# A change to a kernel

A Trainium2 kernel in raw Bass. Each change is traced through the code before it is run; then its result is given, and at the end why.

## The inputs

From the reference program:

~~~python
kernel_name = 'mk_vit_tower_d2_tok_img768_r4_accd10'
~~~

The reference program's inputs, by name, type and shape:

~~~text
x: float32 [4, 3, 224, 224]
L0_tok_conv_w: float32 [192, 3, 4, 4]
L0_tok_conv_b: float32 [192]
L0_tok_k_w: float32 [96, 192]
L0_tok_k_b: float32 [96]
L0_tok_v_w: float32 [96, 192]
L0_tok_v_b: float32 [96]
L0_tok_q_w: float32 [96, 192]
L0_tok_q_b: float32 [96]
L0_tok_proj_w: float32 [192, 96]
L0_tok_proj_b: float32 [192]
L0_attn_Wq: float32 [192, 64]
L0_attn_Wk: float32 [192, 64]
L0_attn_Wv: float32 [192, 192]
L0_attn_Wf: float32 [192, 64]
L0_attn_bf: float32 [64]
L0_attn_Wo: float32 [192, 192]
L0_attn_gamma: float32 [192]
L0_attn_beta: float32 [192]
L0_ffn_w1: float32 [192, 96]
L0_ffn_b1: float32 [96]
L0_ffn_w2: float32 [96, 8]
L0_ffn_b2: float32 [8]
L0_ffn_down_w: float32 [8, 192, 256]
L0_ffn_down_b: float32 [8, 256]
L0_ffn_up_w: float32 [8, 256, 192]
L0_ffn_gamma: float32 [192]
L0_ffn_beta: float32 [192]
L1_attn_w_qkv: float32 [576, 192]
L1_attn_w_proj: float32 [192, 192]
L1_attn_b_proj: float32 [192]
L1_ffn_w_in: float32 [1024, 192]
L1_ffn_g_in: float32 [192]
L1_ffn_w_out: float32 [192, 512]
L1_ffn_g_out: float32 [512]
~~~

## The kernel

This version passes the check below. Parts that the changes do not touch are left out, as marked.

~~~python
from contextlib import ExitStack
import concourse.bass as bass
from concourse import mybir
F32 = mybir.dt.float32
F32R = mybir.dt.float32r
BF16 = mybir.dt.bfloat16
U32 = mybir.dt.uint32
I32 = mybir.dt.int32
ACT = mybir.ActivationFunctionType
ALU = mybir.AluOpType
AX = mybir.AxisListType
B = 4
TOK = 3136
D = 192
KC = 96
T = 112
# ... lines 17 to 55 left out
def mixer_phase(nc, ins, h, bns, eye, held):
    with ExitStack() as ctx:
        sb, ps, sem = allocator(nc, ctx, held)
        conv = sb("conv", [KC, 2, X1])
        wqkv = sb("wqkv", [KC, 3, 2, 96])
# ... lines 61 to 95 left out
        w_in = sem("w_in")
# ... lines 97 to 134 left out
        def _(sp):
            sp.dma_start(conv[:], ins["conv"]).then_inc(w_in, 16)
            sp.dma_start(wqkv[:], ins["wqkv"]).then_inc(w_in, 16)
            sp.dma_start(bqkv[:], ins["bqkv"]).then_inc(w_in, 16)
            sp.dma_start(projT[:], ins["projT"]).then_inc(w_in, 16)
            sp.dma_start(projb[:], ins["projb"]).then_inc(w_in, 16)
            sp.dma_start(e48[:], ins["e48"]).then_inc(w_in, 16)
            sp.dma_start(eye[:], ins["eye"]).then_inc(w_in, 16)
# ... lines 143 to 239 left out
        def _(pe):
            pe.wait_ge(w_in, 16 * 7)
# ... lines 242 to 389 left out
        def _(dve):
            dve.wait_ge(w_in, 16 * 7)
# ... lines 392 to 536 left out
def attend_route_phase(nc, ins, h, bns, mean, rstd, minus, eye, held, gate, slot, shift, tile_e, tile_r, down,
# ... lines 538 to 542 left out
    with ExitStack() as ctx:
# ... lines 544 to 548 left out
        wo = sb("wo", [KC, 2, D])
        betb = sb("betb", [KC, 2, T])
        brow = sb("brow2", [T, D])
        gam = sb("gam", [KC, 2])
        bet = sb("bet", [KC, 2])
        sgn = sb("sgn", [128, 1])
        mask = sb("mask", [T, T])
        ones = sb("ones_scan", [128, CH])
# ... lines 557 to 578 left out
        nT = sb("nT2", [KC, 2, CH])
        w1 = sb("w1_3", [KC, 2, KC])
        b1 = sb("b1_3", [KC, 1])
        w2 = sb("w2_3", [KC + 1, E])
        earlier = sb("before3", [T, T], F32R)
        all_rows = sb("ones3", [T, T], F32R)
        number = sb("number3", [T, E])
        before = sb("before_in3", [T, T])
# ... lines 587 to 592 left out
        xrT = sb("xrT3", [KC, 2, CH])
        r1 = sb("r1", [KC + 1, CH])
# ... lines 595 to 598 left out
        both = sb("both3", [T, TPC, 1])
# ... lines 600 to 619 left out
        pqk = ps("pqk2", [128, 512])
        pff = ps("pff2", [128, 512])
        pvo = ps("pvo2", [T, 2, 512])
        pat = ps("pat2", [T, 512])
        pst = ps("pst2", [128, 512])
        prt = pat[0:KC, 0:CH]
        plg = pat[:, CH:CH + TPC * E]
        prk = pat[:, 0:(TPC + 1) * E]
        names = ("w_in", "w_ready", "brow_mm", "minus_out", "xn_ready", "xtr_mm", "xn_half", "xH_out", "xL_out", "wx_in", "wx_high", "wx_low", "qk_mm", "ff_mm", "v_mm",
# ... lines 629 to 631 left out
        S = {n: sem(f"{n}_2") for n in names}
        route_names = ("w_in", "w_ready", "down_in", "high", "split", "cleared", "ranks_ready", "stat_out", "agg_out", "veps_out", "rstd_out", "off_out",
# ... lines 634 to 642 left out
        def _(sp):
            sp.dma_start(wx[:], ins["wx"]).then_inc(S["wx_in"], 16)
            for dst, name in ((bff, "bff"), (gam, "gam2"),
                              (bet, "bet2"), (sgn, "sgn"), (mask, "mask")):
                sp.dma_start(dst[:], ins[name]).then_inc(S["w_in"], 16)
            sp.dma_start(wo[:], ins["wo2"]).then_inc(S["w_in"], 16)
            for dst, name in ((w1[:], "w1"), (b1[:], "b1"), (w2[:], "w2"), (before[:], "before"),
                              (number[:], "number"), (region[:], "region"), (steps[:], "steps")):
                sp.dma_start(dst, ins[name]).then_inc(R["w_in"], 16)
            for half in range(2):
                sp.dma_start(down[:, :, 2 + half, :].bitcast(F32), ins["down"][:, half]).then_inc(down_in[half], 16)
            sp.wait_ge(R["w_ready"], 2)
# ... lines 655 to 663 left out
            sp.wait_ge(R["filled"], 16 * (2 * E - 1))
        @block.gpsimd
        def _(pool):
            for n, (buf, value) in enumerate(((ones[:], 1.0), (eps5[:], 1e-5), (mhalf[:], -0.5),
                                              (vt[:, :, D:V1], 1.0), (qt[M:128], 0.0), (kt[M:128], 0.0),
                                              (ktok[:, :, M:128], 0.0))):
                nc.gpsimd.memset(buf, value).then_inc(S["w_ready"], 1)
                pool.wait_ge(S["w_ready"], n + 1)
            for n, (buf, value) in enumerate(((r1[KC:KC + 1], 1.0), (zero[:], 0.0))):
                nc.gpsimd.memset(buf, value).then_inc(R["w_ready"], 1)
                pool.wait_ge(R["w_ready"], n + 1)
            def factor(g):
                if g:
                    pool.wait_ge(S["rst_out"], g)
                pool.wait_ge(S["agg_out"], g + 1)
                nc.gpsimd.tensor_tensor(veps[:], agg[:, :, 1], eps5[:], ALU.add).then_inc(S["poolc"], 1)
                pool.wait_ge(S["poolc"], g + 1)
                nc.gpsimd.tensor_tensor(rst[:], veps[:], mhalf[:], ALU.pow).then_inc(S["rst_out"], 1)
            def factor_route(r):
                if r:
                    pool.wait_ge(R["rstd_out"], r)
                pool.wait_ge(R["agg_out"], r + 1)
                nc.gpsimd.tensor_tensor(veps3[:], agg3[:, :, 1], eps5[:], ALU.add).then_inc(R["veps_out"], 1)
                pool.wait_ge(R["veps_out"], r + 1)
                nc.gpsimd.tensor_tensor(rstd[:, r * TPC:(r + 1) * TPC], veps3[:], mhalf[:], ALU.pow).then_inc(
                    R["rstd_out"], 1)
            def scatter(r, tiles):
                if 0 in tiles:
                    pool.wait_ge(R["idx_out"], r + 1)
                for q in tiles:
                    for k in range(2):
                        nc.gpsimd.indirect_dma_start(
                            rows_in, bass.IndirectOffsetOnAxis(ap=idx[r % G3][:, 2 * q + k:2 * q + k + 1], axis=0),
                            xr[r % G3][:, q, :], None).then_inc(scattered[r % G3], 16)
            for g in range(NC + 4):
                if here(g - 4):
                    scatter(g - 4, (0, 1))
                if here(g - 1):
                    factor(g - 1)
                if here(g - 4):
                    scatter(g - 4, (2, 3))
                if here(g - 1):
                    factor_route(g - 1)
                if g == NC + 2:
                    pool.wait_ge(R["high"], 2)
                    nc.gpsimd.memset(down[64:128, :, 3, :].bitcast(F32), 0.0).then_inc(R["cleared"], 1)
                    pool.wait_ge(R["cleared"], 1)
            pool.wait_ge(R["split"], 2)
            for i in range(G3):
# ... lines 713 to 728 stand in the diff
                    pe.wait_ge(R["rT_out"], g - 2)
                for q in range(TPC):
                    for c in range(2):
                        mm = pe.transpose(ptr[:, c, q * T:(q + 1) * T], xn[g % 2][:, q, c * 128:(c + 1) * 128],
                                          eye[0:T, 0:T])
                mm.then_inc(S["xtr_mm"], 1)
            def project(g):
                pe.wait_ge(S["xL_out"], g + 1)
                if g == 0:
                    pe.wait_ge(S["wx_low"], 1)
                for dst, cols, done in ((pff, slice(128, 256), "ff_mm"), (pqk, slice(0, 128), "qk_mm")):
                    steps_ = ((wxh[:, 0, cols], xh[:, 0, :]), (wxh[:, 0, cols], xl[:]), (wxl[:, 0, cols], xh[:, 0, :]),
                              (wxh[:, 1, cols], xh[:, 1, :]), (wxl[:, 1, cols], xh[:, 1, :]))
                    for n, (w, x) in enumerate(steps_):
                        mm = pe.matmul(dst[:, 0:CH], w, x, start=(n == 0), stop=(n == 4))
                    mm.then_inc(S[done], 1)
            def values(g):
                if g:
                    pe.wait_ge(S["hh_out"], g)
                wh, wl = wxh[:, :, 256:256 + D], wxl[:, :, 256:256 + D]
                for q in range(TPC):
                    ts = slice(q * T, (q + 1) * T)
                    steps_ = ((xh[:, 0, ts], wh[:, 0]), (xh[:, 0, ts], wl[:, 0]), (xl[:, ts], wh[:, 0]),
                              (xh[:, 1, ts], wh[:, 1]), (xh[:, 1, ts], wl[:, 1]))
                    for n, (x, w) in enumerate(steps_):
                        mm = pe.matmul(pvo[:, q // 2, (q % 2) * VS:(q % 2) * VS + D], x, w,
                                       start=(n == 0), stop=(n == 4), skip_group_check=True)
                    if q % 2 == 1:
                        mm.then_inc(S["v_mm"], 1)
            def weights(g):
                pe.wait_ge(S["qk_out"], g + 1)
                for q in range(TPC):
                    mm = pe.matmul(pat[:, q * T:(q + 1) * T], kt[:, q * T:(q + 1) * T], qt[:, q * T:(q + 1) * T],
                                   start=True, stop=True)
                mm.then_inc(S["at_mm"], 1)
                for q in range(TPC):
                    mm = pe.transpose(pff[0:T, q * 128:(q + 1) * 128], kt[:, q * T:(q + 1) * T], eye[:])
                mm.then_inc(S["ktr_mm"], 1)
            def attend(g, tiles):
                reset = g % CPI == 0
                if 0 in tiles:
                    if g:
                        pe.wait_ge(S["h_half"], g)
                    pe.wait_ge(S["v_out"], 2 * g + 2)
                    pe.wait_ge(S["ktok_out"], g + 1)
                    pe.wait_ge(S["at_out"], g + 1)
                elif g:
                    pe.wait_ge(S["h_out"], g)
                for q in tiles:
                    if g or q:
                        pe.wait_ge(S["snap_out"], g * TPC + q)
                    num = pvo[:, q // 2, (q % 2) * VS:(q % 2) * VS + V1]
                    pe.matmul(pst[:, 0:V1], ktok[:, q, :], vt[:, q, :], start=(reset and q == 0), stop=True,
                              skip_group_check=True).then_inc(S["st_mm"], 1)
                    mm = pe.matmul(num, at[:, q, :], vt[:, q, :], start=True, stop=(reset and q == 0),
                                   skip_group_check=True)
                    if not (reset and q == 0):
                        mm = pe.matmul(num, qt[:, q * T:(q + 1) * T], snap[:, q, :], start=False, stop=True,
                                       skip_group_check=True)
                if TPC - 1 in tiles:
                    mm.then_inc(S["num_mm"], 1)
            def transpose_n(g):
                pe.wait_ge(S["hh_out"], g + 1)
                for q in range(TPC):
                    for c in range(2):
                        mm = pe.transpose(ptr[0:KC, c, q * T:(q + 1) * T], hh[:, q, c * KC:(c + 1) * KC], eye[0:T, 0:T])
# ... lines 795 to 800 stand in the diff
                    for c in range(2):
                        mm = pe.matmul(pvo[:, q // 2, (q % 2) * VS:(q % 2) * VS + D], nT[:, c, q * T:(q + 1) * T],
                                       wo[:, c, :], start=(c == 0), stop=(c == 1), skip_group_check=True)
                    if q % 2 == 1:
                        mm.then_inc(S["wo_mm"], 1)
            def transpose_r(r):
                pe.wait_ge(R["xr_ready"], r + 1)
                pe.wait_ge(S["nT_out"], min(r + 2, NC))
                if r:
                    pe.wait_ge(R["rT_out"], r)
                for q in range(TPC):
                    for c in range(2):
                        mm = pe.transpose(ptr[0:KC, c, q * T:(q + 1) * T], xr[r % G3][:, q, c * KC:(c + 1) * KC],
                                          eye[0:T, 0:T])
                mm.then_inc(R["rtr_mm"], 1)
            def router(r):
                pe.wait_ge(R["rT_out"], r + 1)
                if r:
                    pe.wait_ge(R["rank_out"], r)
                for c in range(2):
                    mm = pe.matmul(prt, w1[:, c, :], xrT[:, c, :], start=(c == 0), stop=(c == 1))
                mm.then_inc(R["r1_mm"], 1)
            def logits(r):
                pe.wait_ge(R["r1_out"], r + 1)
                for q in range(TPC):
                    mm = pe.matmul(plg[:, q * E:(q + 1) * E], r1[:, q * T:(q + 1) * T], w2[:], start=True, stop=True,
                                   skip_group_check=True)
                mm.then_inc(R["lg_mm"], 1)
            def rank(r):
                pe.wait_ge(R["sel_out"], r + 1)
                if here(r + 3):
                    pe.wait_ge(S["at_out"], r + 4)
                out = prk.rearrange("p (q e) -> p q e", e=E)
                one = all_rows[:]
                pe.matmul(out[:, 0:1, :], earlier[:], sel[:, 0:1, :], start=True, stop=True, skip_group_check=True)
                pe.matmul(out[:, 1:TPC + 1, :], one, sel[:, 0:1, :].broadcast_to([T, TPC, E]), start=True, stop=False,
                          skip_group_check=True)
                pe.matmul(out[:, 1:TPC, :], earlier[:], sel[:, 1:TPC, :], start=False, stop=False, skip_group_check=True)
                for q in range(1, TPC):
                    mm = pe.matmul(out[:, q + 1:TPC + 1, :], one,
                                   sel[:, q:q + 1, :].broadcast_to([T, TPC - q, E]), start=False, stop=(q == TPC - 1),
                                   skip_group_check=True)
                mm.then_inc(R["rank_mm"], 1)
# ... lines 844 to 854 stand in the diff
                    rank(g - 3)
                if here(g - 2):
                    transpose_r(g - 2)
                if here(g) and here(g - 1):
                    wo_out(g - 1, (2, 3))
                if here(g):
                    attend(g, (0, 1))
                if here(g + 1):
                    transpose_x(g + 1)
                if here(g - 1) and here(g - 3):
                    rank(g - 3)
                if here(g):
                    attend(g, (2, 3))
                if here(g - 2):
                    router(g - 2)
                if here(g + 1):
                    project(g + 1)
                if here(g):
                    transpose_n(g)
                if here(g - 2):
                    logits(g - 2)
                if here(g + 1):
                    values(g + 1)
                if here(g):
                    wo_out(g, (0, 1))
        @block.scalar
        def _(act):
            nc.scalar.preload_act_table_set("natural_log_exp_and_others")
            act.wait_ge(S["minus_out"], 1)
            def normalise(g, tiles):
                if 0 in tiles and g >= 2:
                    act.wait_ge(S["xtr_mm"], g - 1)
                for q in tiles:
                    t = g * TPC + q
                    ac = nc.scalar.activation(xn[g % 2][:, q, 0:D], h[:, t, :], ACT.Identity, bias=minus[:, t:t + 1],
                                              scale=rstd[:, t:t + 1])
                if TPC - 1 in tiles:
                    ac.then_inc(S["xn_half"], 1)
                    act.wait_ge(S["xn_half"], g + 1)
                    nc.scalar.copy(xn[g % 2][:, :, D:256], xn[g % 2][:, :, 128:D]).then_inc(S["xn_ready"], 1)
            def normalise_route(r, tiles):
                if 0 in tiles:
                    act.wait_ge(R["off_out"], r + 1)
                    if r >= G3:
                        act.wait_ge(scattered[r % G3], 16 * 2 * TPC * (r // G3))
                x = xr[r % G3]
                for q in tiles:
                    t = r * TPC + q
                    ac = nc.scalar.activation(x[:, q, 0:D], h[:, t, :], ACT.Identity, bias=minus[:, t:t + 1],
                                              scale=rstd[:, t:t + 1])
                if TPC - 1 in tiles:
                    ac.then_inc(R["half_out"], 1)
                    act.wait_ge(R["half_out"], r + 1)
                    nc.scalar.copy(x[:, :, D:256], x[:, :, 128:D]).then_inc(R["xr_ready"], 1)
            def take_r(r):
                act.wait_ge(R["rtr_mm"], r + 1)
                nc.scalar.copy(xrT[:, :, :], ptr[0:KC, :, 0:CH]).then_inc(R["rT_out"], 1)
            def take_hidden(r):
                nc.scalar.preload_act_table(ACT.Gelu)
                act.wait_ge(R["r1_mm"], r + 1)
                nc.scalar.activation(r1[0:KC], prt, ACT.Gelu, bias=b1[:]).then_inc(R["r1_out"], 1)
                nc.scalar.preload_act_table_set("natural_log_exp_and_others")
            def take_ex(r):
                act.wait_ge(R["lg_out"], r + 1)
                nc.scalar.activation(ex[:], lg[:], ACT.Exp).then_inc(R["ex_out"], 1)
            def take_n(g):
                act.wait_ge(S["ntr_mm"], g + 1)
                nc.scalar.copy(nT[:, :, :], ptr[0:KC, :, 0:CH]).then_inc(S["nT_out"], 1)
            def gate(g):
                act.wait_ge(S["gate_in"], g + 1)
                nc.scalar.activation(gates[:], gates[:], ACT.Exp, scale=-1.0).then_inc(S["gate_out"], 1)
                act.wait_ge(S["gate_out"], 2 * g + 1)
                nc.scalar.activation(gates[:], gates[:], ACT.Ln, bias=1.0).then_inc(S["gate_out"], 1)
                act.wait_ge(S["elu_in"], g + 1)
                nc.scalar.activation(elu[:], elu[:], ACT.Exp).then_inc(S["elu_out"], 1)
            def values_out(g, i):
                act.wait_ge(S["v_mm"], 2 * g + i + 1)
                nc.scalar.copy(vt[:, 2 * i:2 * i + 2, 0:D],
                               pvo[:, i, 0:2 * VS].rearrange("p (q v) -> p q v", q=2)[:, :, 0:D]).then_inc(
                                   S["v_out"], 1)
            def decay(g):
                act.wait_ge(S["cum_out"], g + 1)
                nc.scalar.activation(dec[:], cum[:], ACT.Exp, scale=sgn[:]).then_inc(S["dec_out"], 1)
            def keys_out(g):
                act.wait_ge(S["ktr_mm"], g + 1)
                nc.scalar.copy(ktok[:, :, 0:M],
                               pff[0:T, 0:TPC * 128].rearrange("p (q m) -> p q m", q=TPC)[:, :, 0:M]).then_inc(
                    S["ktok_out"], 1)
            def high_x(g):
                act.wait_ge(S["xtr_mm"], g + 1)
                nc.scalar.copy(xh[:, :, :], ptr[:, :, 0:CH]).then_inc(S["xH_out"], 1)
            def states(g, tiles):
                for q in tiles:
                    act.wait_ge(S["st_mm"], g * TPC + q + 1)
                    nc.scalar.copy(snap[:, (q + 1) % TPC, :], pst[:, 0:V1]).then_inc(S["snap_out"], 1)
            def high(half):
                act.wait_ge(down_in[half], 16)
                nc.scalar.copy(down[:, :, half, :], down[:, :, 2 + half, :].bitcast(F32)).then_inc(R["high"], 1)
# ... lines 953 to 960 stand in the diff
            for i in range(2):
                values_out(0, i)
            for g in range(NC + 3):
                if here(g):
                    keys_out(g)
                if here(g + 2):
                    normalise(g + 2, (0,))
                if here(g - 2):
                    take_r(g - 2)
                if g == NC:
                    high(0)
                    high(1)
                if here(g + 2):
                    normalise(g + 2, (1,))
                if here(g):
                    states(g, (0,))
                if here(g + 2):
                    normalise(g + 2, (2,))
                if here(g):
                    states(g, (1,))
                if here(g + 2):
                    normalise(g + 2, (3,))
                if here(g + 1):
                    high_x(g + 1)
                if here(g):
                    states(g, (2, 3))
                if here(g - 2):
                    take_hidden(g - 2)
                if here(g + 1):
                    gate(g + 1)
                if here(g):
                    take_n(g)
                if here(g + 1):
                    values_out(g + 1, 0)
                    decay(g + 1)
                if here(g - 2):
                    take_ex(g - 2)
                if here(g - 1):
                    normalise_route(g - 1, (0, 1))
                if here(g + 1):
                    values_out(g + 1, 1)
                if here(g - 1):
                    normalise_route(g - 1, (2, 3))
        @block.vector
# ... lines 1005 to 1025 stand in the diff
                nc.vector.tensor_tensor(xh[64:128, 1, :], ptr[64:128, 1, 0:CH], xh[64:128, 1, :].bitcast(F32),
                                        ALU.subtract).then_inc(S["xL_out"], 1)
            def sums_out(g):
                dve.wait_ge(S["num_mm"], g + 1)
                two = [pvo[:, i, 0:2 * VS].rearrange("p (q v) -> p q v", q=2) for i in range(2)]
                for i in range(2):
                    ts = nc.vector.tensor_scalar(den[:, 2 * i:2 * i + 2, :], two[i][:, :, D:V1], 1e-6, None, ALU.add)
                ts.then_inc(S["hhc"], 1)
                dve.wait_ge(S["hhc"], 3 * g + 1)
                nc.vector.reciprocal(den[:], den[:]).then_inc(S["hhc"], 1)
                dve.wait_ge(S["hhc"], 3 * g + 2)
                for q in range(TPC):
                    ts = nc.vector.tensor_scalar(hh[:, q, :], two[q // 2][:, q % 2, 0:D], den[:, q, :], None, ALU.mult)
                ts.then_inc(S["hh_out"], 1)
            def sums_stats(g, tiles):
                dve.wait_ge(S["hh_out"], g + 1)
                for q in tiles:
                    bs = nc.vector.bn_stats(bn[:, q, :], hh[:, q, :])
                if TPC - 1 in tiles:
                    bs.then_inc(S["hhc"], 1)
            def sums_aggr(g):
                dve.wait_ge(S["hhc"], 3 * g + 3)
                for q in range(TPC):
                    ag = nc.vector.bn_aggr(agg[:, q, :], bn[:, q, :])
                ag.then_inc(S["agg_out"], 1)
            def gate_in(g):
                dve.wait_ge(S["ff_mm"], g + 1)
                nc.vector.tensor_scalar(gates[:], pff[:, 0:CH], bff[:], ZMIN, ALU.add, ALU.max).then_inc(S["gate_in"], 1)
            def elu_in(g):
                dve.wait_ge(S["qk_mm"], g + 1)
                nc.vector.tensor_scalar(elu[:], pqk[:, 0:CH], 0.0, None, ALU.min).then_inc(S["elu_in"], 1)
            def scan(g):
                dve.wait_ge(S["gate_out"], 2 * g + 2)
                nc.vector.tensor_tensor_scan(cum[:], ones[:], gates[:], 0.0 if g % CPI == 0 else tail[:],
                                             ALU.mult, ALU.subtract).then_inc(S["dvec"], 1)
                dve.wait_ge(S["dvec"], 3 * g + 1)
                nc.vector.tensor_copy(tail[:], cum[:, CH - 1:CH]).then_inc(S["dvec"], 1)
                dve.wait_ge(S["dvec"], 3 * g + 2)
                nc.vector.tensor_scalar(cum[:], cum[:], -20.0, 20.0, ALU.max, ALU.min).then_inc(S["cum_out"], 1)
            def elu_out(g):
                dve.wait_ge(S["elu_out"], g + 1)
                nc.vector.scalar_tensor_tensor(elu[:], pqk[:, 0:CH], 0.0, elu[:], ALU.max, ALU.add).then_inc(S["dvec"], 1)
            def q_and_k(g):
                dve.wait_ge(S["dvec"], 3 * g + 3)
                dve.wait_ge(S["dec_out"], g + 1)
                nc.vector.scalar_tensor_tensor(qt[0:M, :], elu[0:M, :], M ** -0.5, dec[0:M, :], ALU.mult, ALU.mult)
                nc.vector.tensor_tensor(kt[0:M, :], elu[M:128, :], dec[M:128, :], ALU.mult).then_inc(S["qk_out"], 1)
            def mask_weights(g):
                dve.wait_ge(S["at_mm"], g + 1)
                nc.vector.tensor_tensor(at[:, :, :], pat[:, 0:CH].rearrange("p (q t) -> p q t", q=TPC),
# ... lines 1076 to 1084 left out
            def add_bias(g):
                dve.wait_ge(S["h_out"], g + 1)
                hs = h[:, g * TPC:(g + 1) * TPC, :]
                nc.vector.tensor_tensor(hs, hs, brow[:].unsqueeze(1).broadcast_to([T, TPC, D]),
# ... lines 1089 to 1098 left out
            def offset(r):
                dve.wait_ge(R["rstd_out"], r + 1)
                ts = slice(r * TPC, (r + 1) * TPC)
                nc.vector.scalar_tensor_tensor(minus[:, ts], agg3[:, :, 0], -1.0, rstd[:, ts], ALU.mult,
# ... lines 1103 to 1126 left out
                link(nc.vector.tensor_tensor(pick[:], number[:].unsqueeze(1).unsqueeze(1).broadcast_to([T, TPC, 2, E]),
                                             which[:, :, 0:2].unsqueeze(3).broadcast_to([T, TPC, 2, E]), ALU.is_equal))
                nc.vector.tensor_tensor(sel[:], pick[:, :, 0, :], pick[:, :, 1, :], ALU.add).then_inc(R["sel_out"], 1)
            def share(r):
                link(nc.vector.scalar_tensor_tensor(both[:], total[:], 1e-8, both[:], ALU.mult, ALU.add))
                link(nc.vector.reciprocal(both[:], both[:]))
                link(nc.vector.tensor_tensor(gate[:, r * TPC:(r + 1) * TPC, :], top[:, :, 0:2],
                                             both[:].broadcast_to([T, TPC, 2]), ALU.mult))
            def take_rank(r):
                dve.wait_ge(R["rank_mm"], r + 1)
                nc.vector.tensor_tensor(pos[:], prk[:, 0:TPC * E].rearrange("p (q e) -> p q e", e=E),
                                        run[:].unsqueeze(1).broadcast_to([T, TPC, E]), ALU.add).then_inc(R["pos_out"], 1)
                dve.wait_ge(R["pos_out"], r + 1)
                nc.vector.tensor_tensor(run[:], prk[:, TPC * E:(TPC + 1) * E], run[:], ALU.add).then_inc(R["rank_out"], 1)
            def places(r):
                link(nc.vector.tensor_tensor(spot[:], pick[:], pos[:].unsqueeze(2).broadcast_to([T, TPC, 2, E]), ALU.mult))
                link(nc.vector.tensor_reduce(row[:], spot[:].rearrange("p q k e -> p (q k) e"), AX.X, ALU.add))
                nc.vector.tensor_copy(idx[r % G3][:], row[:]).then_inc(R["idx_out"], 1)
                link(nc.vector.tensor_copy(slot[:, r * 2 * TPC:(r + 1) * 2 * TPC], row[:]))
            def split_low(half):
                rows = slice(0, 64 if half == 1 else 128)
                dve.wait_ge(R["high"], half + 1)
                lo = down[rows, :, 2 + half, :]
                nc.vector.tensor_tensor(lo, lo.bitcast(F32), down[rows, :, half, :].bitcast(F32),
                                        ALU.subtract).then_inc(R["split"], 1)
            def map_tiles():
                nc.vector.tensor_copy(fill[:], run[0:1]).then_inc(R["map_out"], 1)
                nc.vector.tensor_tensor(count[:], run[:], region[:], ALU.subtract)
                K = TOK * B // CH
                link(nc.vector.tensor_scalar(bound[:], steps[:, 0:K], float(CH), None, ALU.mult))
                link(nc.vector.tensor_tensor(more[:], count[:].unsqueeze(2).broadcast_to([T, E, K]),
                                             bound[:].unsqueeze(1).broadcast_to([T, E, K]), ALU.is_gt))
                link(nc.vector.tensor_reduce(need[:], more[:], AX.X, ALU.add))
                link(nc.vector.tensor_tensor_scan(cumul[:], ones[0:T, 0:E], need[:], 0.0, ALU.mult, ALU.add))
                link(nc.vector.tensor_tensor(past, cumul[0:1].unsqueeze(1).broadcast_to([1, 64, E]),
                                             steps[0:1].unsqueeze(2).broadcast_to([1, 64, E]), ALU.is_le))
                link(nc.vector.tensor_tensor(gone, past, need[0:1].unsqueeze(1).broadcast_to([1, 64, E]), ALU.mult))
                link(nc.vector.tensor_reduce(which_e[:], past, AX.X, ALU.add))
                link(nc.vector.tensor_reduce(gone_t[:], gone, AX.X, ALU.add))
                nc.vector.tensor_scalar(tile_e[:], which_e[:], float(E - 1), None, ALU.min).then_inc(R["map_out"], 1)
                link(nc.vector.tensor_tensor(gone_t[:], steps[0:1], gone_t[:], ALU.subtract))
                link(nc.vector.tensor_scalar(which_e[:], which_e[:], float(REGION), None, ALU.mult))
                nc.vector.scalar_tensor_tensor(tile_r[:], gone_t[:], float(CH), which_e[:], ALU.mult,
                                               ALU.add).then_inc(R["map_out"], 1)
                nc.vector.tensor_scalar(shift[:, 1:E], need[:, 0:E - 1], float(CH), float(REGION), ALU.mult,
                                        ALU.subtract)
            dve.wait_ge(S["wx_high"], 1)
            nc.vector.tensor_tensor(wxl[:, 0], wx[:, 0], wxh[:, 0].bitcast(F32), ALU.subtract)
            nc.vector.tensor_tensor(wxl[64:128, 1], wxh[64:128, 1].bitcast(F32), wxh[64:128, 1].bitcast(F32), ALU.subtract)
# ... lines 1176 to 1186 stand in the diff
            nc.vector.tensor_copy(all_rows[:], ones[0:T, 0:T]).then_inc(R["ranks_ready"], 1)
# ... lines 1188 to 1193 stand in the diff
                    add_out(g - 1, 0)
                if here(g - 3):
                    choose(g - 3)
                if here(g - 1):
                    add_out(g - 1, 1)
                    add_bias(g - 1)
                    take_stats(g - 1)
                if here(g - 3):
                    take_rank(g - 3)
                if here(g + 1):
                    low_x(g + 1)
                if here(g):
                    sums_out(g)
                if here(g - 1):
                    offset(g - 1)
                if here(g - 3):
                    places(g - 3)
                if g == NC + 2:
                    map_tiles()
                if here(g + 1):
                    gate_in(g + 1)
                    elu_in(g + 1)
                if here(g):
                    sums_stats(g, (0, 1))
                if here(g + 1):
                    scan(g + 1)
                    elu_out(g + 1)
                if g >= NC and g - NC < 2:
                    split_low(g - NC)
                if here(g - 2):
                    softmax_head(g - 2)
                if here(g + 1):
                    q_and_k(g + 1)
                if here(g):
                    sums_stats(g, (2, 3))
                    sums_aggr(g)
                if here(g - 3):
                    share(g - 3)
def expert_phases(nc, ins, h, bns, mean, rstd, minus, eye, held, scattered):
    with ExitStack() as ctx:
        sb, ps, sem = allocator(nc, ctx)
        rows_in = nc.dram_tensor("rows_in", [ROWS, 256], F32, kind="Internal").ap()
        rows_out = nc.dram_tensor("rows_out", [NTILE * CH, D], F32, kind="Internal").ap()
        gate = sb("gate3", [T, NT, 2])
        slot = sb("slot3", [T, NT * 2])
        place = sb("place3", [T, NT * 2], U32)
        shift = sb("shift3", [T, E])
        with ExitStack() as inner:
            sbi, _, _ = allocator(nc, inner)
# ... lines 1243 to 1251 left out
def tile_phase(nc, ins, eye, down, slot, place, shift, tile_e, tile_r, rows_in, rows_out, held):
    with ExitStack() as ctx:
# ... lines 1254 to 1269 left out
        py = [ps(f"py3_{i}", [T, 2, 512]) for i in range(2)]
        names = ("w_in", "xtr_mm", "xT_out", "xL_out", "down_mm", "z_out", "zl_out", "up_mm", "y_out", "dvec", "high", "split")
        S = {n: sem(f"{n}_3b") for n in names}
# ... lines 1273 to 1277 left out
        def tiles(eng, tile):
# ... lines 1279 to 1288 left out
        def _(sp):
            sp.dma_start(downb[:], ins["downb"]).then_inc(S["w_in"], 16)
# ... lines 1291 to 1293 left out
            def load(t, i):
                src = rows(rows_in, t)
                if after(t, 2):
                    sp.wait_ge(S["w_in"], 16)
                    sp.wait_ge(S["xtr_mm"], t - 1)
                sp.dma_start(xb[i][:].rearrange("p q d -> p (q d)"), src).then_inc(x_in[i], 16)
            def load_down(t, i):
                e = sp.value_load(tile_e[0:1, bass.ds(t, 1)], min_val=0, max_val=E - 1)
                src = down[:].bitcast(F32)[:, bass.ds(e, 1)].rearrange("p e w d -> p (e w d)")
                if after(t, 2):
                    sp.wait_ge(S["w_in"], 16)
# ... lines 1305 to 1319 left out
            tiles(sp, tile)
# ... lines 1321 to 1323 left out
        def _(pe):
# ... lines 1325 to 1369 left out
            tiles(pe, tile)
            up(NTILE - 1, (NTILE - 1) % 2)
        @block.scalar
        def _(act):
            nc.scalar.preload_act_table(ACT.Gelu)
            act.wait_ge(S["w_in"], 16)
# ... lines 1376 to 1380 left out
            def gelu(t, i):
                e = act.value_load(tile_e[0:1, bass.ds(t, 1)], min_val=0, max_val=E - 1)
                for m in range(2):
                    bias = downb[:, bass.ds(2 * e + m, 1)]
                    act.wait_ge(S["w_in"], 16)
# ... lines 1386 to 1390 left out
            def store(t, i):
                act.wait_ge(S["w_in"], 16)
# ... lines 1393 to 1408 left out
            tiles(act, tile)
# ... lines 1410 to 1412 left out
        def _(pool):
# ... lines 1414 to 1420 left out
            tiles(pool, tile)
        @block.vector
        def _(dve):
# ... lines 1424 to 1464 left out
            tiles(dve, tile)
            take_y(NTILE - 1, (NTILE - 1) % 2, (NTILE - 1) // 2)
def linear_attention_phase(nc, ins, h, bns, rstd, minus, eye, gate, place, rows_out):
# ... lines 1468 to 1472 left out
    with ExitStack() as ctx:
        sb, ps, sem = allocator(nc, ctx)
        gam = sb("gam3", [T, D])
        bet = sb("bet3", [T, D])
# ... lines 1477 to 1514 left out
        pqk = [ps(f"pqk4_{i}", [128, 512]) for i in range(2)]
        pg = [ps(f"pg4_{i}", [128, 512]) for i in range(2)]
        po = ps("po4", [T, 2, 512])
        names = ("e_in", "w_in", "w_ready", "xa_out", "half_out", "acc_out", "stat_out", "agg_out", "veps_out",
# ... lines 1519 to 1522 left out
        S = {n: sem(f"{n}_4") for n in names}
# ... lines 1524 to 1530 left out
        def _(sp):
            sp.dma_start(gam[:], ins["gam3"]).then_inc(S["e_in"], 16)
            sp.dma_start(bet[:], ins["bet3"]).then_inc(S["e_in"], 16)
            for dst, name in ((wT[:], "wT4"), (wq[:], "wq4"), (wpT[:], "wpT4"), (heads[:], "heads"),
                              (wimg[RB:RB + 1, 1, :], "bproj4")):
                sp.dma_start(dst, ins[name]).then_inc(S["w_in"], 16)
        @block.gpsimd
        def _(pool):
            for n, (buf, value) in enumerate(((eps5[:], 1e-5), (mhalf[:], -0.5), (xTB[RB:RB + 1], 1.0),
                                              (wl[64:128, 1, :].bitcast(F32), 0.0))):
                nc.gpsimd.memset(buf, value).then_inc(S["w_ready"], 1)
                pool.wait_ge(S["w_ready"], n + 1)
            def gather_rows(g, tiles):
                if 0 in tiles and g >= 2:
                    pool.wait_ge(S["acc_out"], g - 1)
                for q in tiles:
# ... lines 1547 to 1575 left out
        def _(pe):
            pe.wait_ge(S["w_in"], 16 * NW)
            pe.wait_ge(S["w_ready"], 4)
# ... lines 1579 to 1597 left out
            def q_and_k(g, b, c):
                for m in range(3):
# ... lines 1600 to 1612 left out
                    for n, (w, x) in enumerate(steps):
                        mm = pe.matmul(pqk[m % 2][:, 0:CH], w, x, start=(n == 0), stop=(n == 4))
                    mm.then_inc(S["qk_mm"], 1)
            def map_out(n):
                if n % CPI == 0:
                    pe.wait_ge(S["wi_out"], n // CPI + 1)
                for r in range(2):
                    pe.wait_ge(S["h_out"], 2 * n + r + 1)
                    for i in range(2):
                        ts = slice((2 * r + i) * T, (2 * r + i + 1) * T)
                        dst = po[:, r, i * D:(i + 1) * D]
                        pe.matmul(dst, xTA[:, n % RING, ts], wimg[:, 0, :], start=True, stop=False,
                                  skip_group_check=True)
                        mm = pe.matmul(dst, xTB[:, n % RING, ts], wimg[0:RB + 1, 1, :], start=False, stop=True,
                                       skip_group_check=True)
                    mm.then_inc(S["o_mm"], 1)
            def turn_gram(b):
                pe.wait_ge(S["g_out"], b + 1)
                pe.wait_ge(S["b_sum"], CPI * (b + 1))
                pe.transpose(pqk[1][:, 0:128], gsb[:, 0, D - 128:D], eye[:]).then_inc(S["gt_mm"], 1)
            def two(i, cols):
                return pqk[1][0:ROWS4[i], i * D:i * D + cols]
# ... lines 1635 to 1694 left out
        def _(act):
# ... lines 1696 to 1729 left out
            def magnitudes(g, c, m):
# ... lines 1731 to 1733 left out
                nc.scalar.activation(junk[:], pqk[0][:, 0:CH], ACT.Abs,
# ... lines 1735 to 1757 left out
        def _(dve):
# ... lines 1759 to 1782 left out
            def add_moe(g):
                hs = h[:, g * TPC:(g + 1) * TPC, :]
                dve.wait_ge(S["nrm_out"], g + 1)
                nc.vector.tensor_tensor(yf[:], yf[:], gam[:].unsqueeze(1).broadcast_to([T, TPC, D]),
                                        ALU.mult).then_inc(S["dvec3"], 1)
                nc.vector.tensor_tensor(hs, hs, bet[:].unsqueeze(1).broadcast_to([T, TPC, D]),
# ... lines 1789 to 1822 left out
            def two(i, cols):
                return pqk[1][0:ROWS4[i], i * D:i * D + cols]
# ... lines 1825 to 1829 left out
            def gram_turned(b):
                dve.wait_ge(S["gt_mm"], b + 1)
                nc.vector.tensor_copy(gsb[0:RB, 1, 0:128], pqk[1][128 - RB:128, 0:128]).then_inc(S["gt_out"], 1)
# ... lines 1833 to 1850 left out
            def map_projected(b):
                dve.wait_ge(S["m1_mm"], b + 1)
                for i, r in enumerate(ROWS4):
                    ts = nc.vector.tensor_scalar(m1[0:r, i, :], two(i, D), scale[0:r, i:i + 1], None, ALU.mult)
                ts.then_inc(S["m1_out"], 1)
# ... lines 1856 to 1872 left out
            dve.wait_ge(S["w_in"], 16 * NW)
            split_weights()
            dve.wait_ge(S["e_in"], 32)
            for s in range(-3, NC):
# ... lines 1877 to 1899 left out
                if s >= 0:
                    dve.wait_ge(S["qk_mm"], 3 * s + 2)
                    nc.vector.tensor_reduce(sums[b % 2][:, 1, c:c + 1], pqk[1][:, 0:CH], AX.X, ALU.add,
# ... lines 1903 to 1914 left out
def bit_ffn_phase(nc, ins, h, bns, mean, rstd, var, eye, out):
    HID = 512
    MAGIC = 12582912.0
    with ExitStack() as ctx:
        sb, ps, sem = allocator(nc, ctx)
        win = sb("win5", [KC, 2, 2 * HID])
        wout = sb("wout5", [128, 4, D])
        winq = sb("winq5", [KC, 2, 2 * HID], BF16)
# ... lines 1923 to 1925 left out
        ones = sb("ones5", [128, 128])
# ... lines 1927 to 1937 left out
        xT = sb("xT5", [KC, 2, CH], BF16)
# ... lines 1939 to 1955 left out
        pxt = ps("pxt5", [KC, 2, CH], BF16)
# ... lines 1957 to 1960 left out
        names = ("w_in", "w_ready", "wc", "wsum_mm", "xq_out", "xtr_mm", "xT_out", "in_mm", "up_mm", "sg_out", "y_out", "yg_out",
                 "ssq_out", "r2_in", "r2_out", "gin_in", "yq_out", "ytr_mm", "yT_out", "o_mm", "o_out", "stored", "dvec",
                 "dvec2", "xg_out", "am_out", "fac_in", "fac_out", "poolc", "d2_out", "xr_out", "yr_out", "s2_out", "ya_out")
        S = {n: sem(f"{n}_5") for n in names}
# ... lines 1965 to 1968 left out
        def _(sp):
            sp.dma_start(gin[:], ins["gin5"]).then_inc(S["gin_in"], 16)
            for dst, name in ((win[:], "win5"), (wout[:], "wout5"), (gout[:], "gout5")):
                sp.dma_start(dst, ins[name]).then_inc(S["w_in"], 16)
# ... lines 1973 to 1979 left out
        def _(pool):
            nc.gpsimd.memset(ones[:], 1.0).then_inc(S["w_ready"], 1)
            pool.wait_ge(S["w_ready"], 1)
            nc.gpsimd.memset(mhalf[:], -0.5).then_inc(S["w_ready"], 1)
            pool.wait_ge(S["w_ready"], 2)
            pool.wait_ge(S["w_in"], 16 * NW)
# ... lines 1986 to 1999 left out
        def _(pe):
            pe.wait_ge(S["w_ready"], 2)
            pe.wait_ge(S["wc"], 1)
            pe.matmul(pup[0][:, 0:1], ones[:], wsum[:, 1:2], start=True, stop=True)
            pe.matmul(pga[0][:, 0:1], ones[:], wsum[:, 0:1], start=True, stop=True).then_inc(
                S["wsum_mm"], 1)
            pe.wait_ge(S["w_ready"], 2 + 3)
            def transpose_in(g):
# ... lines 2008 to 2010 left out
                for q in range(TPC):
                    for c in range(2):
                        mm = pe.transpose(pxt[:, c, q * T:(q + 1) * T], xq[:, q, c * KC:(c + 1) * KC], eyeb[0:T, 0:T])
# ... lines 2014 to 2062 left out
        def _(act):
# ... lines 2064 to 2066 left out
            act.wait_ge(S["w_ready"], 2 + 3)
# ... lines 2068 to 2120 left out
        def _(dve):
# ... lines 2122 to 2135 left out
            dve.wait_ge(S["w_ready"], 2)
# ... lines 2137 to 2142 left out
            nc.vector.tensor_tensor(fac[:], fac[:], rstd[:], ALU.mult).then_inc(S["w_ready"], 1)
# ... lines 2144 to 2146 left out
            dve.wait_ge(S["w_in"], 16 * NW)
            link(nc.vector.memset(wsum[:], 0.0))
            link(nc.vector.tensor_reduce(wsum[0:KC, 0:1], win[:], AX.XY, ALU.add, apply_absolute_value=True))
# ... lines 2150 to 2155 left out
            link(nc.vector.tensor_scalar(win[:], win[:], wsc[0:KC, 2:3], MAGIC, ALU.mult, ALU.add))
            link(nc.vector.tensor_scalar(win[:], win[:], MAGIC, 1.0, ALU.subtract, ALU.min))
            nc.vector.tensor_scalar(winq[:], win[:], -1.0, None, ALU.max).then_inc(S["w_ready"], 1)
            link(nc.vector.tensor_scalar(wout[:], wout[:], wsc[:, 3:4], MAGIC, ALU.mult, ALU.add))
            link(nc.vector.tensor_scalar(wout[:], wout[:], MAGIC, 1.0, ALU.subtract, ALU.min))
            nc.vector.tensor_scalar(woutq[:], wout[:], -1.0, None, ALU.max).then_inc(S["w_ready"], 1)
            dve.wait_ge(S["w_ready"], 5)
# ... lines 2163 to 2271 left out
def kernel(**inputs):
# ... lines 2273 to 2278 left out
    x1 = np.ones((B, X1, TOK), np.float32)
# ... lines 2280 to 2289 left out
    lay["conv"] = conv.reshape(2, KC, X1).transpose(1, 0, 2)
    w = np.stack([f["L0_tok_q_w"].T, f["L0_tok_k_w"].T, f["L0_tok_v_w"].T])
    lay["wqkv"] = w.reshape(3, 2, KC, 96).transpose(2, 0, 1, 3)
# ... lines 2293 to 2308 left out
    lay["gam2"] = f["L0_attn_gamma"].reshape(2, KC).T
    lay["bet2"] = f["L0_attn_beta"].reshape(2, KC).T
    lay["sgn"] = np.repeat(np.float32([1.0, -1.0]), 64)[:, None]
    lay["mask"] = np.triu(np.ones((T, T), np.float32))
# ... lines 2313 to 2325 left out
    lay["before"] = np.triu(np.ones((T, T), np.float32), 1)
# ... lines 2327 to 2332 left out
    lay["heads"] = np.kron(np.eye(8, dtype=np.float32), np.ones((16, 16), np.float32))
# ... lines 2334 to 2348 left out
~~~

## The check

Each version is built for the chip and then run in the instruction-level simulator with its race detector on. The run must end, and the outputs must be finite and agree with the reference within bounds. A version can fail by a data race, a semaphore race, a deadlock, NaN or inf, wrong values, a read of memory that it has not written, or a refusal by the build. The simulator fills memory that was never written with NaN and refuses most reads of bytes that still belong to an earlier tile.

## Change 1, to the kernel above

~~~diff
--- before.py
+++ after.py
@@ -713,16 +713,17 @@
                 pool.wait_ge(scattered[i], 16 * 2 * TPC * len(range(i, NC, G3)))
         @block.tensor
         def _(pe):
-            pe.wait_ge(S["w_in"], 16 * 6)
-            pe.wait_ge(S["w_ready"], 8)
-            for c in range(2):
-                mm = pe.matmul(pat[:, 0:D], betb[:, c, :], wo[:, c, :], start=(c == 0), stop=(c == 1))
-            mm.then_inc(S["brow_mm"], 1)
-            pe.wait_ge(S["w_ready"], 9)
-            for c in range(2):
-                mm = pe.matmul(pqk[0:KC, 0:D], ones[0:KC, 0:KC], wo[:, c, :], start=(c == 0), stop=(c == 1))
-            mm.then_inc(S["brow_mm"], 1)
-            pe.wait_ge(S["w_ready"], 10)
+            def bias_row():
+                pe.wait_ge(S["w_in"], 16 * 6)
+                pe.wait_ge(S["w_ready"], 8)
+                for c in range(2):
+                    mm = pe.matmul(pst[0:T, 0:D], betb[:, c, :], wo[:, c, :], start=(c == 0), stop=(c == 1))
+                mm.then_inc(S["brow_mm"], 1)
+            def column_sums():
+                pe.wait_ge(S["w_ready"], 9)
+                for c in range(2):
+                    mm = pe.matmul(pst[0:KC, 256:256 + D], ones[0:KC, 0:KC], wo[:, c, :], start=(c == 0), stop=(c == 1))
+                mm.then_inc(S["brow_mm"], 1)
             def transpose_x(g):
                 pe.wait_ge(S["xn_ready"], g + 1)
                 if here(g - 3):
@@ -795,6 +796,8 @@
                 mm.then_inc(S["ntr_mm"], 1)
             def wo_out(g, tiles):
                 pe.wait_ge(S["nT_out"], g + 1)
+                if g == 0 and 0 in tiles:
+                    pe.wait_ge(S["w_ready"], 10)
                 for q in tiles:
                     if q % 2 == 0 and g + 1 < NC:
                         pe.wait_ge(S["v_out"], 2 * g + 3 + q // 2)
@@ -844,11 +847,14 @@
             transpose_x(0)
             project(0)
             values(0)
+            bias_row()
             pe.wait_ge(R["w_in"], 16 * NR)
             pe.wait_ge(R["ranks_ready"], 1)
             for g in range(NC + 3):
                 if here(g):
                     weights(g)
+                    if g == 0:
+                        column_sums()
                 elif here(g - 1):
                     wo_out(g - 1, (2, 3))
                 if not here(g - 1) and here(g - 3):
@@ -953,8 +959,9 @@
             normalise(0, range(TPC))
             act.wait_ge(S["wx_in"], 16)
             nc.scalar.copy(wxh[:], wx[:]).then_inc(S["wx_high"], 1)
-            act.wait_ge(S["w_ready"], 10)
             high_x(0)
+            act.wait_ge(S["w_in"], 16 * 6)
+            act.wait_ge(S["w_ready"], 7)
             normalise(1, range(TPC))
             gate(0)
             decay(0)
@@ -1005,21 +1012,24 @@
         def _(dve):
             nc.vector.scalar_tensor_tensor(minus[:], mean[:], -1.0, rstd[:], ALU.mult, ALU.mult).then_inc(
                 S["minus_out"], 1)
-            dve.wait_ge(S["w_in"], 16 * 6)
-            dve.wait_ge(S["w_ready"], 7)
-            for c in range(2):
-                ts = nc.vector.tensor_scalar(betb[:, c, :], ones[0:KC, 0:T], bet[:, c:c + 1], None, ALU.mult)
-            ts.then_inc(S["w_ready"], 1)
-            dve.wait_ge(S["brow_mm"], 1)
-            nc.vector.tensor_copy(brow[:], pat[:, 0:D])
-            for c in range(2):
-                ts = nc.vector.tensor_scalar(wo[:, c, :], wo[:, c, :], gam[:, c:c + 1], None, ALU.mult)
-            ts.then_inc(S["w_ready"], 1)
-            dve.wait_ge(S["brow_mm"], 2)
-            for c in range(2):
-                ts = nc.vector.scalar_tensor_tensor(wo[:, c, :], pqk[0:KC, 0:D], -1.0 / D, wo[:, c, :],
-                                                    ALU.mult, ALU.add)
-            ts.then_inc(S["w_ready"], 1)
+            def bias_columns():
+                dve.wait_ge(S["w_in"], 16 * 6)
+                dve.wait_ge(S["w_ready"], 7)
+                for c in range(2):
+                    ts = nc.vector.tensor_scalar(betb[:, c, :], ones[0:KC, 0:T], bet[:, c:c + 1], None, ALU.mult)
+                ts.then_inc(S["w_ready"], 1)
+            def bias_row_out():
+                dve.wait_ge(S["brow_mm"], 1)
+                nc.vector.tensor_copy(brow[:], pst[0:T, 0:D])
+                for c in range(2):
+                    ts = nc.vector.tensor_scalar(wo[:, c, :], wo[:, c, :], gam[:, c:c + 1], None, ALU.mult)
+                ts.then_inc(S["w_ready"], 1)
+            def centre_output():
+                dve.wait_ge(S["brow_mm"], 2)
+                for c in range(2):
+                    ts = nc.vector.scalar_tensor_tensor(wo[:, c, :], pst[0:KC, 256:256 + D], -1.0 / D, wo[:, c, :],
+                                                        ALU.mult, ALU.add)
+                ts.then_inc(S["w_ready"], 1)
             def low_x(g):
                 dve.wait_ge(S["xH_out"], g + 1)
                 nc.vector.tensor_tensor(xl[:], ptr[:, 0, 0:CH], xh[:, 0, :].bitcast(F32), ALU.subtract)
@@ -1176,11 +1186,13 @@
             nc.vector.tensor_tensor(wxl[0:64, 1], wx[0:64, 1], wxh[0:64, 1].bitcast(F32),
                                     ALU.subtract).then_inc(S["wx_low"], 1)
             low_x(0)
+            bias_columns()
             gate_in(0)
             elu_in(0)
             scan(0)
             elu_out(0)
             q_and_k(0)
+            bias_row_out()
             dve.wait_ge(R["w_in"], 16 * NR)
             nc.vector.tensor_copy(run[:], region[:])
             nc.vector.tensor_copy(earlier[:], before[:])
@@ -1188,6 +1200,8 @@
             for g in range(NC + 3):
                 if here(g):
                     mask_weights(g)
+                    if g == 0:
+                        centre_output()
                 if here(g - 3):
                     largest(g - 3)
                 if here(g - 1):
~~~

### Trace

1. The diff, hunk by hunk.
   - PE start: the opening block becomes `bias_row()` (waits `w_in` 96 and `w_ready` 8, writes `pst[0:T, 0:D]`, increments `brow_mm`) and `column_sums()` (waits `w_ready` 9, writes `pst[0:KC, 256:256 + D]`, increments `brow_mm`). The old targets were `pat` and `pqk`. The PE wait for 10 leaves this place.
   - `wo_out`: at g = 0 with tile 0 it now waits `w_ready` 10.
   - PE main: `bias_row()` follows `values(0)`; `column_sums()` follows `weights(0)`.
   - ACT: the wait for `w_ready` 10 is dropped; after `high_x(0)` come waits for `w_in` 96 and `w_ready` 7.
   - DVE: the setup becomes `bias_columns`, `bias_row_out` and `centre_output`, reading `pst`.
   - DVE main: `bias_columns()` after `low_x(0)`, `bias_row_out()` after `q_and_k(0)`, `centre_output()` after `mask_weights(0)`.

2. Semaphore `w_ready`. Pool makes seven increments, each followed by `pool.wait_ge(S["w_ready"], n + 1)`. DVE adds the eighth only after `dve.wait_ge(S["w_ready"], 7)`, the ninth after `brow_mm` 1 and the tenth after `brow_mm` 2. Each value has one possible source, so no wait at 7, 8, 9 or 10 can be met by a different increment.

3. What did the removed waits protect? On PE, the early waits covered the Pool memsets of `qt[M:128]`, `kt[M:128]`, `ktok` and the ones column of `vt`. `transpose_x(0)`, `project(0)` and `values(0)` use `xn`, `xh`, `xl` and the split weights, which have their own waits (`xn_ready`, `xL_out`, `wx_low`), and `eye`, loaded in `mixer_phase`. The first PE read of `kt` and `qt` is in `weights(0)`, after `bias_row()` has waited for 8. The seven memsets are therefore ordered before it.

   On ACT, `decay(0)` reads `sgn`, covered by the new `w_in` 96. There are six DMAs on that semaphore: `bff`, `gam`, `bet`, `sgn`, `mask` and `wo`, so 96 is the full count. `high_x(0)` waits `xtr_mm` 1 and needs none of them.

   On DVE, the first user of `bff` is `gate_in(0)`, after `bias_columns()` and its `w_in` wait.

4. Does the new order contain a cycle?
   - `bias_row` needs 8, which follows `low_x(0)`, which needs `xH_out` from ACT, whose `high_x(0)` waits for `xtr_mm` 1.
   - `project(0)` needs `xL_out` 1 and `wx_low` 1, both issued on DVE before `bias_columns`.
   - `q_and_k(0)` needs `ff_mm`, `qk_mm` and ACT's `gate(0)` and `decay(0)`; ACT waits only for 7 before those.
   - `bias_row_out` needs `brow_mm` 1, which PE gives before it waits for `ranks_ready`.
   - `weights(0)` needs `qk_out` 1, already given; `column_sums` needs 9, already given; `centre_output` needs `brow_mm` 2, next on PE.
   - `wo_out(0, (0, 1))` needs 10, and no DVE step before `centre_output` waits on `wo_out`.

   The chain runs forward throughout.

5. `wo` is rewritten twice. PE reads it in `bias_row`; DVE scales it after `brow_mm` 1. PE reads it again after 9; DVE centres it after `brow_mm` 2. The first ordinary read is in `wo_out(0, (0, 1))`, behind the wait for 10. `brow` is copied before the ninth increment and used only in `add_bias`, far later; the DVE wait on `brow_mm` 2 sits behind that increment. Both buffers hold up.

6. The bank `pst` is `[128, 512]` fp32: 512 × 4 = 2048 bytes, one bank. `bias_row` writes bytes 0 to 767 of it and `column_sums` bytes 1024 to 1791. Does `column_sums` write while DVE is still copying `brow`? It waits for 9, which DVE increments on an instruction after that copy, so no.

7. Who next touches `pst` after `column_sums`? PE at g = 0 runs `weights(0)`, `column_sums()`, skips the branches for g − 1, g − 2 and g − 3, and enters `attend(0, (0, 1))`. Its waits are `v_out` 2, `ktok_out` 1 and `at_out` 1; `h_half` is skipped because g is 0, and `snap_out` is skipped for q = 0. The first matmul then is `pe.matmul(pst[:, 0:V1], ktok[:, q, :], vt[:, q, :], start=(reset and q == 0), ...)`, on all 128 partitions.

   Who reads `pst` meanwhile? `centre_output` on DVE waits `brow_mm` 2 and runs two `scalar_tensor_tensor` instructions reading `pst[0:KC, 256:256 + D]`. Only then is `w_ready` raised to 10.

8. Is there an edge from that DVE read to the PE write?
   - `v_out` and `ktok_out` come from ACT, which no longer waits on 10.
   - `at_out` belongs to the mask step; the end of that `tensor_tensor` is left out, but `mask_weights(0)` is called before `centre_output()`, and nothing in `centre_output` increments `at_out`.
   - The only wait for 10 is in `wo_out`, which PE reaches after both `attend` calls.

   So nothing orders them. The timing also brings them together: the end of the mask step releases PE into `attend` just as DVE moves on to `centre_output`, `brow_mm` 2 having probably arrived during the mask step.

9. Do separate columns save it? The matmul covers columns from 0 up to V1, and the read covers 256 to 447. With `vt[:, :, D:V1]` holding the ones column beside D = 192, the bytes appear disjoint. The Trainium skill's PSUM page, however, says that a TensorE write and a VectorE read in the same bank and 32-partition quadrant collide even at disjoint columns, and tells authors to guard by bank × quadrant. Here quadrants 0 to 2 are shared. The same bank is also read by ACT in `states(0, (0,))`, equally unordered with DVE.

10. Does `start=True` spoil the column sums? It clears written bits in the bank, not data, so the values in columns 256 to 447 would survive. That leaves the collision as the fault, not an accumulation error. The state chain is unaffected: q = 0 sets the bits for columns 0 to V1 and later tiles add to them.

11. Weighing. Semaphore values, memory initialisation, `wo`, `brow` and progress all trace through. The one open place is bank `pst` at g = 0: DVE's `centre_output` read against PE's first state matmul, with no ordering wait. It is first met in the first loop trip. The remaining doubt is whether the detector works by bank or by bytes, as the columns differ. The forecast is a data race in the form of a PSUM bank conflict.

Verdict before the run: it fails with a data race (chance of passing: 20 in 100).

### Result

The version failed with a data race.

~~~text
PsumBankConflict: PSUM bank conflict (core 0): DVE READ(pst2) and the earlier PE WRITE(pst2) both use PSUM bank 7, partitions 0-31, and nothing orders them: the earlier instruction is PE instruction #4261 and engine DVE is only synchronized with PE instructions through #4260.
Prior Instruction I-6234 :  PE Matmult wait:S[at_out_2]>=1 out=[dt.float32@pst2_set:[[512, 128], [1, 193]]] in=[dt.float32@vt2_set:[[772, 112], [1, 193]], dt.float32@ktok2_set:[[512, 112], [1, 128]]] start_tensor_calc=True stop_tensor_calc=True tile_size=(128, 128) tile_position=(0, 0)  update:S[st_mm_2]++1
Current Instruction I-10973 : DVE TensorScalarPtr wait:S[brow_mm_2]>=2 out=[dt.float32@wo_set:[[384, 96], [1, 192]]] in=[dt.float32@pst2_set+256:[[512, 96], [1, 192]], -0.005208333333333333, dt.float32@wo_set:[[384, 96], [1, 192]]] op0=AluOpType.mult reverse0=False op1=AluOpType.add reverse1=False apply_transpose=False is_tensor_scalar_addr=False is_scalar_tensor_tensor=True is_tensor_tensor_scan=False negate_second_output=False 
~~~

## Trying a fix

Steps 7 to 9 found it: I-6234, PE instruction #4261, is the first `attend(0, (0, 1))` matmul into `pst2`; I-10973 is a `centre_output` read at `pst2_set+256`. They share bank 7, and DVE's `brow_mm_2` wait covers PE only through #4260.

~~~diff
--- before.py
+++ after.py
@@ -774,4 +774,6 @@
                     pe.wait_ge(S["ktok_out"], g + 1)
                     pe.wait_ge(S["at_out"], g + 1)
+                    if g == 0:
+                        pe.wait_ge(S["w_ready"], 10)
                 elif g:
                     pe.wait_ge(S["h_out"], g)
~~~

The tenth `w_ready` increment sits on the second DVE read, so both reads end before PE writes `pst`; `states(0, (0,))` follows through `st_mm`. No cycle arises: `centre_output` needs only `brow_mm` 2, which `column_sums()` gives before `attend`, and `mask_weights(0)` needs only `weights(0)`. No count changes, and the later wait in `wo_out` is already met. A second fault hidden in left-out lines is the remaining risk, and it looks small. Chance of passing: 93 in 100.

The patched version passed the check.

The run confirms that waiting for `w_ready` 10 ahead of the first state matmul is enough for the check; the patched version was not run on a chip. The patch cures the fault. It gives up the overlap of the first `attend` with `centre_output`, and leaves the wait in `wo_out` redundant. The try's claim that `mask_weights(0)` needs only `weights(0)` rests partly on left-out lines, since the end of that function is not printed; the run ended, so no cycle lay there. The scalar read's order through `st_mm` was not tested alone.

## Why change 1 failed

The deciding rule, in the Trainium skill's PSUM page, is that accesses by two engines to one bank and quadrant need ordering even at different columns. Before the change the sums went to `pqk`, and a tensor wait for `w_ready` 10 preceded all loop work. That page says a real overlap raises `PSUM_COLLISION` and can corrupt the read, so a chip run could end in that error with wrong data.

The trace in hindsight. Steps 7 to 9 decided it, naming the pair, the missing edge and the rule. The recount agrees: bytes 0 to 767 and 1024 to 1791, six DMAs for 96, shared quadrants 0 to 2. The message reports only partitions 0-31.

Step 11's doubt, bank or bytes, is settled: the checker objected despite disjoint columns. Step 8's "having probably arrived" was a timing guess, and its treatment of `at_out` met a left-out line; the message prints that wait and no edge that orders the pair. Step 5 on `brow` also rested partly on left-out lines.

Step 9's second suspicion, the scalar read of `pst` in `states(0, (0,))`, is gone from the patched version: that read waits for `st_mm`, which there follows `w_ready` 10.

To carry over. When setup work is moved into a pipeline and its scratch result shares a PSUM bank with loop data, check that the last reader's completion is ordered, by a wait or a chain of waits, before the next access by another engine, read or write, to that bank and quadrant, even at other columns.
